# A change to a kernel

A Trainium2 kernel in raw Bass. Each change is traced through the code before it is run; then its result is given, and at the end why.

## The inputs

The reference program's inputs, by name, type and shape:

~~~text
L0_attn_x: float32 [4, 1024, 256]
L0_attn_Wq: float32 [256, 256]
L0_attn_bq: float32 [256]
L0_attn_Wk: float32 [256, 256]
L0_attn_bk: float32 [256]
L0_attn_Wv: float32 [256, 256]
L0_attn_bv: float32 [256]
L0_attn_Wo: float32 [256, 256]
L0_attn_bo: float32 [256]
L0_ffn_Wr: float32 [32, 256]
L0_ffn_U: float32 [32, 256, 16]
L0_ffn_V: float32 [32, 16, 256]
L0_ffn_attr: float32 [32, 32]
L0_ffn_Wa: float32 [1, 32]
L1_attn_Wq: float32 [256, 256]
L1_attn_Wk: float32 [256, 256]
L1_attn_Wv: float32 [256, 256]
L1_attn_Wo: float32 [256, 256]
L1_ffn_weight: float32 [256, 256]
L1_ffn_gamma: float32 [256]
L1_ffn_beta: float32 [256]
L1_ffn_ln_weight: float32 [256]
L1_ffn_ln_bias: float32 [256]
~~~

## The kernel

This version passes the check below. Parts that the changes do not touch are left out, as marked.

~~~python
import concourse.bass as bass
from concourse import mybir
from contextlib import ExitStack
import numpy as np
F32 = mybir.dt.float32
BF16 = mybir.dt.bfloat16
ALU = mybir.AluOpType
ACT = mybir.ActivationFunctionType
AX = mybir.AxisListType
P = 128
B, T, D = 4, 1024, 256
HEADS, DH = 16, 16
NT = T // P
KC = D // P
GH = 4
NG = HEADS // GH
SLOTS, RANK = 32, 16
FF = SLOTS * RANK
FC = FF // P
VA = DH + 1
HC = P // DH
EPS = 1e-5
Q_PARTS = (0, 0, 1, 0, 2, 1)
K_PARTS = (0, 1, 0, 2, 0, 1)
KR = len(Q_PARTS) * DH
KM = KR + 3
BIG = 3.0e38
SCALE = (1.0 / np.sqrt(DH), 1.0 / np.sqrt(T))
def max_units():
    out = []
    for qb in range(NT):
        for seg in range(1 if qb < 4 else 2):
            w = 512 if seg == 0 and qb >= 4 else (qb % 4 + 1) * P
            n = min(512 // w, GH)
            if qb == 0:
                n = 2
            out += [(seg, qb, j, n, w, seg == 1 or qb < 4) for j in range(0, GH, n)]
    return out
def exp_units():
    out = []
    for kb in range(NT):
        n = 1 if kb < 4 else (2 if kb < 6 else 4)
        out += [(kb, j, n) for j in range(0, GH, n)]
    return out
MAXU, EXPU = max_units(), exp_units()
NMX, NEX = len(MAXU), len(EXPU)
COPY_AT = 2
def unit_cols(kb, n):
    return (T - kb * P) * n
# ... lines 50 to 58 left out
        for u, (kb, j, _) in enumerate(EXPU):
# ... lines 60 to 104 left out
        bank = free[-2] + hop
# ... lines 106 to 113 left out
        start, _, queue, cost = min(options, key=lambda o: (max(o[0], pe), o[1]))
# ... lines 115 to 132 left out
ST_RANK, PV_RANK, MX_RANK = 3, 4, 2
ORDER = attention_order()
USES = [("max", 0, i) for i in range(NMX)] + [s for s in ORDER if s[0] in ("max", "rows", "out")]
PLACE = {use: i for i, use in enumerate(USES)}
RING_TURN = len(PLACE)
assert RING_TURN % 2 == 0 and NEX % 2 == 0
EARLY = 12
def share(i, n, first=0):
    return range(first + (NMX - first) * i // n, first + (NMX - first) * (i + 1) // n)
WITH_FF = 16
def share_ff(i):
    return range(WITH_FF * i // NT, WITH_FF * (i + 1) // NT)
NW = 2 * 2 * KC
LATE = 2
def chunk(c):
    return "qk"[c % 2], c // 4, c // 2 % 2
# ... lines 149 to 175 left out
class Signal:
    def __init__(self, sem, per, turns=1, credit=0, step=1):
        self.sem, self.per, self.turns, self.credit, self.step = sem, per, turns, credit, step
    def count(self, when, n):
        past = when.past(self.per * self.turns * self.step)
        return past + (when.turn * self.per + n + self.credit) * self.step
class Moment:
    def __init__(self, eng, seq, turn=0, kept=None):
        self.eng, self.seq, self.turn = eng, seq, turn
        self.kept = {} if kept is None else kept
    def at(self, turn):
        return Moment(self.eng, self.seq, turn, self.kept)
    def past(self, rise):
        if self.seq is None:
            return 0
        if rise not in self.kept:
            self.kept[rise] = self.eng.snap(self.seq * rise)
        return self.kept[rise]
def wait_apart(eng, sem, count, spare):
    eng.wait_ge(sem, count)
    eng.sem_inc(spare, 1)
class Chain:
    def __init__(self, eng, mark, turn):
        self.eng, self.mark, self.turn, self.n = eng, mark, turn, 0
    def __call__(self, instruction):
        self.n += 1
        instruction.then_inc(self.mark.sem, 1)
        self.eng.wait_ge(self.mark.sem, self.mark.count(self.turn, self.n))
    def close(self):
        assert self.n == self.mark.per, (self.n, self.mark.per)
def build(nc, a, out):
    ctx = ExitStack()
    nc.disable_value_cache = True
    with ctx:
        def sb(name, shape, dt=F32):
            return ctx.enter_context(nc.sbuf_tensor(name, shape, dt))
        def sem(name):
            return ctx.enter_context(nc.semaphore(name))
        QS = sb("QS", [P, HEADS * T], BF16)
        KS = sb("KS", [P, HEADS * T], BF16)
        PTb = sb("PTb", [P, 2 * GH * T])
        PT = PTb[:, :].rearrange("p (s h q) -> p s h q", s=2, h=GH)
# ... lines 218 to 226 left out
        RA = sb("RA", [P, 6144])
        parts = RA[:, :].bitcast(BF16).rearrange("p (i k o q) -> p i k o q", i=3, k=2, o=KC)
        OT = RA[:, 0:T]
# ... lines 230 to 248 left out
        nmT = sb("nmT", [P, P], BF16)
        stats = sb("stats", [P, NT, 6])
        mv = sb("mv", [P, NT, 2])
        rstd = sb("rstd", [P, NT])
        veps = sb("veps", [P, NT])
        std = sb("std", [P, NT])
        sc = later_v[:, 0:NT * SLOTS].rearrange("p (n s) -> p n s", n=NT)
        top8 = sb("top8", [P, NT, 8])
        pre = later_v[:, 512:1536].rearrange("p (i n s) -> p i n s", i=2, n=NT)
        r1 = later_v[:, 256:512].rearrange("p (n s) -> p n s", n=NT)
        r2 = sb("r2", [P, NT, SLOTS])
        rc = sb("rc", [P, 6, NT])
        awb = sb("awb", [P, SLOTS])
        ident = sb("ident", [P, P])
        identb = sb("identb", [P, P], BF16)
        negmask = sb("negmask", [P, P], BF16)
        negmaskT = sb("negmaskT", [P, P], BF16)
        strict = sb("strict", [P, P])
        ones = sb("ones", [P, P])
        w = {n: sb("w_" + n, [P, KC, D]) for n in
             ("q0", "k0", "v0", "o0", "q1", "k1", "v1", "o1", "f1")}
        w_r = sb("w_r", [P, KC, SLOTS])
        w_u = sb("w_u", [P, KC, FF])
        w_v = sb("w_v", [P, FC, D])
        cos = sb("cos", [P, T])
        sin = sb("sin", [P, T])
        bcol = sb("bcol", [P, 2, KC])
        lncol = sb("lncol", [P, 2, KC])
        brow = sb("brow", [P, 4, D])
        attrT = sb("attrT", [SLOTS, SLOTS])
        waB = sb("waB", [SLOTS, P])
        wmax = sb("wmax", [P, 2])
        ST = ctx.enter_context(nc.psum_tensor("ST", [P, 2048], F32))
        MX = ctx.enter_context(nc.psum_tensor("MX", [P, 1024], F32))
        O = ctx.enter_context(nc.psum_tensor("O", [P, 1024], F32))
        w_in = {n: sem("w_in_" + n) for n in ("first", "qk", "rest")}; const_ok = sem("const_ok"); pool_c = sem("pool_c")
        spare = sem("spare")
        x_in = Signal(sem("x_in"), 1, step=16)
        y_out = Signal(sem("y_out"), 2, credit=1, step=16)
# ... lines 288 to 295 left out
        normed2 = Signal(sem("normed2"), NT)
        biased = [Signal(sem(f"biased{l}"), 1) for l in range(2)]
        part1 = Signal(sem("part1"), NW, turns=2)
        rest1 = Signal(sem("rest1"), NW, turns=2)
        part2 = Signal(sem("part2"), NW, turns=2)
        part3 = Signal(sem("part3"), NW, turns=2)
        proj_ok = Signal(sem("proj_ok"), NW, turns=2)
        stacked = [Signal(sem(f"stacked{o}"), 12, turns=2, step=16) for o in range(KC)]
        suffix_ok = Signal(sem("suffix_ok"), 6)
        max_full = Signal(sem("max_full"), RING_TURN, turns=2)
        max_free = Signal(sem("max_free"), RING_TURN, turns=2, credit=2)
        negmax_parts = Signal(sem("negmax_parts"), 1, turns=2 * NG)
        negmax_in = Signal(sem("negmax_in"), 1, turns=2 * NG, credit=1, step=16)
        st_full = Signal(sem("st_full"), NEX, turns=2 * NG)
        exp_done = Signal(sem("exp_done"), NEX, turns=2 * NG, credit=2)
        pv_done = Signal(sem("pv_done"), NT, turns=2 * NG, credit=NT)
        o_copied = Signal(sem("o_copied"), 2, turns=2 * NG, credit=2)
        clip_ready = Signal(sem("clip_ready"), 1, turns=NG)
        e_ready = Signal(sem("e_ready"), 1, turns=NG)
        ev_ready = Signal(sem("ev_ready"), 1, turns=NG)
        ln_chain = [Signal(sem(f"ln_chain{l}"), n) for l, n in enumerate((8, 16))]
        root = [Signal(sem(f"root{l}"), l + 1) for l in range(2)]
        moe_chain = Signal(sem("moe_chain"), MOE_STEPS)
        ff_chain = Signal(sem("ff_chain"), NT // 2)
        m_chain = [Signal(sem(f"m_chain{l}"), n, turns=NG) for l, n in enumerate((4, 5))]
        o_chain = [Signal(sem(f"o_chain{l}"), n, turns=NG) for l, n in enumerate((2, 4))]
        def slot_of(l, name):
            s = names[l].index(name) % 4
            return ST[:, s * 512:(s + 1) * 512]
        def full_count(l, b, name):
            return unit_full[l].sem, unit_full[l].count(b, names[l].index(name) + 1)
        def free_count(l, b, name):
            i = names[l].index(name)
            c = US[l][i][1]
            return unit_free[l, c].sem, unit_free[l, c].count(b, sum(e == c for _, e in US[l][:i + 1]))
        def bank_of(use):
            i = PLACE[use] % 2
            return MX[:, i * 512:(i + 1) * 512]
        block = ctx.enter_context(nc.Block())
        consts = {n: ap for n, ap in a.items()}
        loads = {n: 0 for n in w_in}
        @block.sync
        def _(sp):
            def load(stage, dst, src):
                sp.dma_start(dst, src).then_inc(w_in[stage], 16)
                loads[stage] += 1
            def load_weight(stage, n):
                load(stage, w[n][:, :, :], a["w_" + n].rearrange("(c p) n -> p c n", p=P))
            def load_x(seq):
                sp.dma_start(x0, seq.rearrange("o (n p) d -> p (o n) d", p=P)).then_inc(x_in.sem, 16)
            load("first", attrT[:, :], a["attrT"])
            load("first", waB[:, :], a["waB"])
            load_x(a["x"][0:1])
            load_weight("first", "f1")
            for i, n in enumerate(("bv", "bo", "gamma", "beta")):
                load("first", brow[:, i, :], a[n].rearrange("(o n) -> o n", o=1).broadcast_to([P, D]))
            load("first", lncol[:, :, :], a["lncol"])
            load_weight("qk", "q0")
            load_weight("qk", "k0")
            load("qk", bcol[:, :, :], a["bcol"])
            load("qk", cos[:, :], a["cos"])
            load("qk", sin[:, :], a["sin"])
            load("rest", w_r[:, :, :], a["w_r"].rearrange("(c p) n -> p c n", p=P))
            for n in ("v0", "o0", "q1", "k1", "v1", "o1"):
                load_weight("rest", n)
                if n == "v0":
                    load("rest", w_u[:, :, :], a["w_u"].rearrange("(c p) n -> p c n", p=P))
                    load("rest", w_v[:, :, :], a["w_v"].rearrange("(c p) n -> p c n", p=P))
            for sig in (y_out, negmax_in, unit_free[0, "act"], unit_free[0, "dve"], unit_free[1, "act"], unit_free[1, "dve"]):
                sp.sem_inc(sig.sem, sig.credit * sig.step)
            with sp.Fori(0, B) as seq:
                b = Moment(sp, seq)
                for l in range(2):
                    turn = b.at(l)
                    if l == 0:
                        sp.wait_ge(biased[0].sem, biased[0].count(b, 1))
                    for ot in range(KC):
                        sp.wait_ge(part3.sem, part3.count(turn, NW // 2 * (ot + 1)))
                        sp.wait_ge(part2.sem, part2.count(turn, NW // 2 * (ot + 1)))
                        sp.wait_ge(part1.sem, part1.count(turn, NW // 2 * (ot + 1)))
                        for term in range(len(Q_PARTS)):
                            for stack, kind, which in ((QS, 0, Q_PARTS), (KS, 1, K_PARTS)):
                                sp.dma_start(stack[term * DH:(term + 1) * DH, ot * HC * T:(ot + 1) * HC * T],
                                             parts[:, which[term], kind, ot, :]).then_inc(stacked[ot].sem, 16)
                    for g in range(NG):
                        sp.wait_ge(max_free.sem, max_free.count(turn, PLACE["rows", g] + 1))
                        sp.dma_start(QS[KR:KM, g * GH * T:(g + 1) * GH * T], nmT[0:3 * GH * NT, :]).then_inc(negmax_in.sem, 16)
                        if (l, g) == (1, 1):
                            sp.wait_ge(st_full.sem, st_full.count(b.at(NG), NEX))
                            load_x(a["x"][1:B + 1][bass.ds(seq, 1)])
                for half in range(2):
                    s, v = free_count(1, b, ("wo", NT // 4 * (half + 1) - 1))
                    sp.wait_ge(s, v)
                    sp.dma_start(out[bass.ds(seq, 1), half * (T // 2):(half + 1) * (T // 2)]
                                 .rearrange("o (n p) d -> p (o n) d", p=P),
                                 y[:, half * (NT // 2):(half + 1) * (NT // 2)]).then_inc(y_out.sem, 16)
            sp.wait_ge(y_out.sem, 16 * (2 * B + y_out.credit))
        W_IN = {n: 16 * c for n, c in loads.items()}
        @block.gpsimd
        def _(pool):
            for t, v in ((ident, 0.0), (identb, 0.0), (negmask, 0.0), (negmaskT, 0.0), (strict, 1.0), (ones, 1.0)):
                pool.memset(t[:, :], v).then_inc(pool_c, 1)
            pool.memset(floor[:, :, :], 0.0).then_inc(pool_c, 1)
            pool.wait_ge(pool_c, 7)
            for t in (ident, identb):
                pool.affine_select(out=t[:, :], in_=t[:, :], compare_op=ALU.not_equal, fill=1.0, base=0,
                                   pattern=[[-1, P]], channel_multiplier=1).then_inc(const_ok, 1)
            pool.affine_select(out=negmask[:, :], in_=negmask[:, :], compare_op=ALU.is_ge, fill=-BIG, base=0,
                               pattern=[[-1, P]], channel_multiplier=1).then_inc(const_ok, 1)
            pool.affine_select(out=negmaskT[:, :], in_=negmaskT[:, :], compare_op=ALU.is_ge, fill=-BIG, base=0,
                               pattern=[[1, P]], channel_multiplier=-1).then_inc(const_ok, 1)
            pool.affine_select(out=strict[:, :], in_=strict[:, :], compare_op=ALU.is_gt, fill=0.0, base=0,
                               pattern=[[-1, P]], channel_multiplier=1).then_inc(const_ok, 1)
            pool.affine_select(out=floor[:, :, :], in_=floor[:, :, :], compare_op=ALU.is_gt, fill=-BIG, base=T - 1,
                               pattern=[[0, GH], [-P, NT]], channel_multiplier=-1).then_inc(const_ok, 1)
            pool.wait_ge(const_ok, 6)
            pool.memset(KS[KR:KM, :], 1.0).then_inc(const_ok, 1)
            pool.wait_ge(const_ok, 7)
            pool.memset(Vaug[:, :], 1.0).then_inc(const_ok, 1)
            pool.wait_ge(wmx, 1)
            pool.partition_all_reduce(wmax[:, 1:2], wmax[:, 0:1], P, bass.bass_isa.ReduceOp.max).then_inc(wmx_all, 1)
            with pool.Fori(0, B) as seq:
                b = Moment(pool, seq)
                for l in range(2):
                    turn = b.at(l)
                    pool.wait_ge(normed[l].sem, normed[l].count(b, NT))
                    if l == 0:
                        pool.wait_ge(unit_free[1, "dve"].sem, unit_free[1, "dve"].count(b, 0))
                    bias = brow[:, 1 if l == 0 else 3, :].unsqueeze(1).broadcast_to([P, NT, D])
                    pool.tensor_tensor(x[:, :, :], x0 if l == 0 else x[:, :, :], bias, ALU.add).then_inc(biased[l].sem, 1)
                    def first_rest(c):
                        kind, ot, hf = c % 2, c // 4, c // 2 % 2
                        if c >= 2:
                            pool.wait_ge(part3.sem, part3.count(turn, c - 1))
                        pool.wait_ge(part1.sem, part1.count(turn, c + 1))
                        pool.tensor_tensor(rest[:, c % 2, :], proj[:, c % 2, :], parts[:, 0, kind, ot, hf * 512:(hf + 1) * 512],
                                           ALU.subtract).then_inc(rest1.sem, 1)
                    def third_part(c):
                        kind, ot, hf = c % 2, c // 4, c // 2 % 2
                        dst = parts[:, :, kind, ot, hf * 512:(hf + 1) * 512]
                        pool.wait_ge(part2.sem, part2.count(turn, c + 1))
                        pool.tensor_tensor(dst[:, 2, :], rest[:, c % 2, :], dst[:, 1, :],
                                           ALU.subtract).then_inc(part3.sem, 1)
                    for c in range(NW // 2 + 1):
                        if c < NW // 2:
                            first_rest(c)
                        if c >= 1:
                            third_part(c - 1)
                    for c in range(NW // 2, NW):
                        first_rest(c)
                        third_part(c)
                    if l == 1:
                        pool.wait_ge(*free_count(1, b, ("v", NT // 2 - 1)))
                        Vt = Vaug[:, :].rearrange("p (n c) -> p n c", n=NT)
                        for n in range(5, -1, -1):
                            prev = Vt[:, 7, :] if n == 5 else suffix[:, n + 1, :]
                            if n < 5:
                                pool.wait_ge(suffix_ok.sem, suffix_ok.count(b, 5 - n))
                            pool.tensor_tensor(suffix[:, n, :], prev, Vt[:, n + 1, :], ALU.add).then_inc(suffix_ok.sem, 1)
                    for g in range(NG):
                        gl = b.at(g)
                        if l == 1:
                            pool.wait_ge(e_ready.sem, e_ready.count(gl, 1))
                            pool.wait_ge(*free_count(1, b, ("later", 0)))
                            if g == 0:
                                pool.wait_ge(stacked[1].sem, stacked[1].count(turn, 2 * len(Q_PARTS)))
                            if g:
                                pool.wait_ge(max_free.sem, max_free.count(turn, PLACE["out", g - 1, 1] + 1))
                            pool.tensor_tensor(
                                ev.rearrange("p (c v) -> p c v", v=VA),
                                later_v[:, g * GH * NT * VA:(g + 1) * GH * NT * VA].rearrange("p (c v) -> p c v", v=VA),
                                e_all[:, g * GH * NT:(g + 1) * GH * NT].unsqueeze(2).broadcast_to([P, GH * NT, VA]),
                                ALU.mult).then_inc(ev_ready.sem, 1)
        CONST_OK = 8
        @block.scalar
        def _(act):
            act.wait_ge(wz, 1)
            act.activation(awb[:, :], ST[:, 0:SLOTS], ACT.Exp, scale=-1.0).then_inc(wz_e, 1)
            act.sem_inc(exp_done.sem, exp_done.credit)
            act.sem_inc(o_copied.sem, o_copied.credit)
            def sqrt(l, when, k):
                act.wait_ge(ln_chain[l].sem, ln_chain[l].count(when, 8 * k + 3))
                act.activation(std[:, :], veps[:, :], ACT.Sqrt).then_inc(root[l].sem, 1)
            sqrt(0, Moment(act, None), 0)
            with act.Fori(0, B) as seq:
                b = Moment(act, seq)
                for l in range(2):
                    turn = b.at(l)
                    free = unit_free[l, "act"].sem
                    if l == 1:
# ... lines 486 to 490 left out
                    def first_part(c):
                        kind, ot, hf = c % 2, c // 4, c // 2 % 2
                        act.wait_ge(proj_ok.sem, proj_ok.count(turn, c + 1))
                        act.activation(parts[:, 0, kind, ot, hf * 512:(hf + 1) * 512], proj[:, c % 2, :],
                                       ACT.Copy).then_inc(part1.sem, 1)
                    def second_part(c):
                        kind, ot, hf = c % 2, c // 4, c // 2 % 2
                        act.wait_ge(rest1.sem, rest1.count(turn, c + 1))
                        act.activation(parts[:, 1, kind, ot, hf * 512:(hf + 1) * 512], rest[:, c % 2, :],
                                       ACT.Copy).then_inc(part2.sem, 1)
# ... lines 501 to 535 left out
                    def copy_rest(g):
                        act.wait_ge(pv_done.sem, pv_done.count(b.at(l * NG + g), NT))
                        act.activation(OT[:, 512:T], O[:, 512:T], ACT.Copy).then_inc(o_copied.sem, 1)
                    for g in range(NG):
# ... lines 540 to 544 left out
                        for u, (kb, j, n) in enumerate(EXPU):
# ... lines 546 to 552 left out
                            act.activation(PT[:, kb % 2, j:j + n, 0:wd], src, ACT.Exp,
                                           scale=float(SCALE[l])).then_inc(exp_done.sem, 1)
                            if g and u == COPY_AT - 1:
                                copy_rest(g - 1)
# ... lines 557 to 567 left out
        def _(dve):
            def moments(link, src, first=0):
                for n in range(first, NT - 1):
                    dve.bn_stats(stats[:, n, :], src[:, n, :])
                link(dve.bn_stats(stats[:, NT - 1, :], src[:, NT - 1, :]))
                wait_apart(dve, link.mark.sem, link.mark.count(link.turn, link.n), spare)
                for n in range(NT - 1):
                    dve.bn_aggr(mv[:, n, :], stats[:, n, :])
                link(dve.bn_aggr(mv[:, NT - 1, :], stats[:, NT - 1, :]))
                link(dve.tensor_scalar(veps[:, :], mv[:, :, 1], EPS, None, ALU.add))
            def normalise(link, roots, src, dst, sig):
                dve.wait_ge(*roots)
                link(dve.reciprocal(rstd[:, :], std[:, :]))
                link(dve.tensor_tensor(std[:, :], rstd[:, :], rstd[:, :], ALU.mult))
                link(dve.tensor_tensor(std[:, :], std[:, :], veps[:, :], ALU.mult))
                link(dve.tensor_scalar(std[:, :], std[:, :], -0.5, 1.5, ALU.mult, ALU.add))
                link(dve.tensor_tensor(rstd[:, :], rstd[:, :], std[:, :], ALU.mult))
                for n in range(NT):
                    dve.tensor_scalar(dst[:, n, :], src[:, n, :], mv[:, n, 0:1], rstd[:, n:n + 1],
                                      ALU.subtract, ALU.mult).then_inc(sig.sem, 1)
            def input_moments(when):
                link = Chain(dve, ln_chain[0], when)
                dve.wait_ge(x_in.sem, x_in.count(when, 1))
                moments(link, x0)
                return link
            def normalise_input(link):
                normalise(link, (root[0].sem, root[0].count(link.turn, 1)), x0, xn0, normed[0])
                link.close()
            dve.wait_ge(wz_e, 1)
            wc = [0]
            def wlink(ins):
                wc[0] += 1
                ins.then_inc(wchain, 1)
                dve.wait_ge(wchain, wc[0])
            wlink(dve.tensor_scalar(awb[:, :], awb[:, :], 1.0, None, ALU.add))
# ... lines 603 to 605 left out
            dve.wait_ge(w_in["first"], W_IN["first"])
            dve.tensor_reduce(wmax[:, 0:1], w["f1"][:, :, :], AX.XY, ALU.max, apply_absolute_value=True).then_inc(wmx, 1)
            wlink(dve.tensor_scalar(scratch, w["f1"][:, :, :], 0.0, None, ALU.is_lt))
            wlink(dve.tensor_scalar(w["f1"][:, :, :], w["f1"][:, :, :], 0.0, None, ALU.is_gt))
# ... lines 610 to 612 left out
            wlink(dve.tensor_scalar(brow[:, 2, :], brow[:, 2, :], wmax[:, 1:2], None, ALU.mult))
            dve.wait_ge(const_ok, CONST_OK)
            dve.sem_inc(max_free.sem, max_free.credit)
            with dve.Fori(0, B) as seq:
                b = Moment(dve, seq)
                for l in range(2):
# ... lines 619 to 627 left out
                    def project(c):
# ... lines 629 to 634 left out
                        if l == 0:
                            dve.scalar_tensor_tensor(rope_a[:, c % 2, :], slot_of(0, (name, ot, hf)),
                                                     bcol[:, kind, ot:ot + 1], cos[:, tok], ALU.add, ALU.mult)
                            for to, at in ((0, P // 2), (P // 2, 0)):
                                half = slice(at, at + P // 2)
                                ins = dve.scalar_tensor_tensor(rope_b[to:to + P // 2, c % 2, :],
                                                               slot_of(0, (name, ot, hf))[half, :],
                                                               bcol[half, kind, ot:ot + 1], sin[half, tok],
                                                               ALU.add, ALU.mult)
                            ins.then_inc(free, 1)
                            dve.wait_ge(*free_count(0, b, (name, ot, hf)))
                            dve.tensor_tensor(proj[:, c % 2, :], rope_a[:, c % 2, :], rope_b[:, c % 2, :],
                                              ALU.add).then_inc(proj_ok.sem, 1)
                        else:
                            dve.tensor_copy(proj[:, c % 2, :], slot_of(1, (name, ot, hf))).then_inc(free, 1)
                            dve.wait_ge(*free_count(1, b, (name, ot, hf)))
                            dve.sem_inc(proj_ok.sem, 1)
                    for c in range(NW // 2):
                        project(c)
# ... lines 654 to 663 left out
                    for i in range(NT // 2):
                        dve.wait_ge(*full_count(l, b, ("v", i)))
                        dst = Vaug[:, :].rearrange("p (n h c) -> p n h c", n=NT, h=HEADS)[:, 2 * i:2 * i + 2, :, 0:DH]
                        src = slot_of(l, ("v", i)).rearrange("p (n h c) -> p n h c", n=2, h=HEADS)
                        for n in range(2):
                            if l == 0:
                                ins = dve.tensor_tensor(dst[:, n], src[:, n],
                                                        brow[:, 0, :].rearrange("p (h c) -> p h c", h=HEADS), ALU.add)
                            else:
                                ins = dve.tensor_copy(dst[:, n], src[:, n])
                        ins.then_inc(free, 1)
                    def arrived(use):
                        dve.wait_ge(max_full.sem, max_full.count(turn, PLACE[use] + 1))
                        return bank_of(use)
                    def row_maxima(g, i):
                        seg, qb, j, n, wd, _ = MAXU[i]
                        if i == 0 and g:
                            dve.wait_ge(negmax_parts.sem, negmax_parts.count(b.at(l * NG + g - 1), 1))
                        bank = arrived(("max", g, i))[:, 0:n * wd].rearrange("p (h k) -> p h k", h=n)
                        dst = mxa[:, j:j + n, qb:qb + 1] if seg == 0 else mxb[:, j:j + n, qb - 4:qb - 3]
                        dve.tensor_reduce(dst, bank, AX.X, ALU.max).then_inc(max_free.sem, 1)
                    def split_maxima(g):
                        dve.wait_ge(max_free.sem, max_free.count(turn, PLACE["max", g, NMX - 1] + 1))
                        m = Chain(dve, m_chain[l], b.at(g))
                        m(dve.tensor_tensor(mxa[:, :, 4:8], mxa[:, :, 4:8], mxb[:, :, :], ALU.max))
                        flat = mxa[:, :, :].rearrange("p h n -> p (h n)")
                        if l == 1:
                            m(dve.tensor_tensor(mxa[:, :, :], mxa[:, :, :], floor[:, :, :], ALU.max))
                            dve.tensor_scalar(e_all[:, g * GH * NT:(g + 1) * GH * NT], flat, -1.0, 0.0,
                                              ALU.mult, ALU.min).then_inc(clip_ready.sem, 1)
                        m(dve.tensor_scalar(nmp[:, 0, :], flat, -1.0, None, ALU.mult))
                        m(dve.scalar_tensor_tensor(mrest[:, :], flat, -1.0, nmp[:, 0, :], ALU.mult, ALU.subtract))
                        m(dve.tensor_copy(nmp[:, 1, :], mrest[:, :]))
                        dve.tensor_tensor(nmp[:, 2, :], mrest[:, :], nmp[:, 1, :], ALU.subtract).then_inc(negmax_parts.sem, 1)
                        m.close()
                    def send_maxima(g):
                        bank = arrived(("rows", g)).bitcast(BF16)
                        dve.wait_ge(negmax_in.sem, negmax_in.count(b.at(l * NG + g), 0))
                        dve.tensor_copy(nmT[0:3 * GH * NT, :], bank[0:3 * GH * NT, 0:P]).then_inc(max_free.sem, 1)
                    o_links = {}
                    def outputs(g, t):
                        c = o_links.setdefault(g, Chain(dve, o_chain[l], b.at(g)))
                        last = ("out", g, 0) if t else ("out", g - 1, 1)
                        if g or t:
                            dve.wait_ge(max_free.sem, max_free.count(turn, PLACE[last] + 1))
                        src = arrived(("out", g, t)).rearrange("p (n h c) -> p n h c", n=4, h=GH)
                        if l == 1:
                            if t == 0:
                                dve.wait_ge(ev_ready.sem, ev_ready.count(b.at(g), 1))
                            add = ev.rearrange("p (h n c) -> p n h c", h=GH, n=NT)[:, 4 * t:4 * t + 4]
                            for n in range(3):
                                dve.tensor_tensor(num[:, n], src[:, n, :, 0:VA], add[:, n], ALU.add)
                            c(dve.tensor_tensor(num[:, 3], src[:, 3, :, 0:VA], add[:, 3], ALU.add))
                            src = num
                        c(dve.reciprocal(rec[:, :, :], src[:, :, :, DH]))
                        dst = attn[:, 4 * t:4 * t + 4, g * GH * DH:(g + 1) * GH * DH]
                        for n in range(4):
                            ins = dve.tensor_tensor(dst[:, n].rearrange("p (h c) -> p h c", h=GH), src[:, n, :, 0:DH],
                                                    rec[:, n, :].unsqueeze(2).broadcast_to([P, GH, DH]), ALU.mult)
                        ins.then_inc(max_free.sem, 1)
                        if t:
                            c.close()
                    def ring_use(use):
                        if use[0] == "max":
                            row_maxima(use[1], use[2])
                            if use[2] == NMX - 1:
                                split_maxima(use[1])
                        elif use[0] == "rows":
                            send_maxima(use[1])
                        else:
                            outputs(use[1], use[2])
                    if l == 0:
                        moe = Chain(dve, moe_chain, b)
                        def early(i):
                            for k in range(EARLY * i // 5, EARLY * (i + 1) // 5):
                                row_maxima(0, k)
# ... lines 740 to 783 left out
                        for n in range(NT + 2):
# ... lines 785 to 794 left out
                            if n >= 2:
# ... lines 796 to 799 left out
                                dve.tensor_tensor(x[:, m, :], slot_of(0, ("ffn", m))[:, 0:D], x[:, m, :],
                                                  ALU.add).then_inc(free, 1)
                            if n < LATE:
                                project(NW - LATE + n)
                            for k in share(2 * n + 1, 2 * NT + 4, EARLY):
                                row_maxima(0, k)
                    else:
                        ff = Chain(dve, ff_chain, b)
                        for i in range(NT // 2):
# ... lines 809 to 813 left out
                            dve.tensor_tensor(x[:, 2 * i:2 * i + 2, :], psum, x[:, 2 * i:2 * i + 2, :],
                                              ALU.add).then_inc(free, 1)
                            for k in share_ff(2 * i):
                                row_maxima(0, k)
# ... lines 818 to 833 left out
                    if l == 1:
                        dve.wait_ge(st_full.sem, st_full.count(b.at(NG + 1), NEX))
                        normalise_input(next_link)
                    for i in range(NT // 2):
                        dve.wait_ge(*full_count(l, b, ("wo", i)))
                        dst = x if l == 0 else y
                        dve.tensor_tensor(dst[:, 2 * i:2 * i + 2, :], slot_of(l, ("wo", i)).rearrange("p (n d) -> p n d", n=2),
                                          x[:, 2 * i:2 * i + 2, :], ALU.add).then_inc(free, 1)
                        if l == 0 and i:
                            dve.wait_ge(*free_count(0, b, ("wo", i - 1)))
# ... lines 844 to 846 left out
        def _(pe):
            pe.wait_ge(w_in["first"], W_IN["first"])
            pe.matmul(ST[:, 0:SLOTS], waB[:, :], attrT[:, :], start=True, stop=True).then_inc(wz, 1)
            pe.wait_ge(wz_e, 1)
            pe.wait_ge(const_ok, CONST_OK)
            pe.wait_ge(w_in["qk"], W_IN["qk"])
            pe.sem_inc(pv_done.sem, pv_done.credit)
            with pe.Fori(0, B) as seq:
                b = Moment(pe, seq)
                for l in range(2):
                    turn = b.at(l)
                    full = unit_full[l].sem
                    L = str(l)
                    def unit(name):
                        i = names[l].index(name)
                        if i % NB4[l] >= 4:
                            pe.wait_ge(*free_count(l, b, names[l][i - 4]))
                        return slot_of(l, name)
                    def transposes(kind, src, i):
                        bank = unit((kind, i))
                        for c in range(KC):
                            for n in range(2):
                                mm = pe.transpose(bank[:, (2 * c + n) * P:(2 * c + n + 1) * P],
                                                  src[:, 2 * i + n, c * P:(c + 1) * P], ident[:, :])
                        mm.then_inc(full, 1)
                    def accumulate(dst, pairs):
                        for i, (lhsT, rhs) in enumerate(pairs):
                            mm = pe.matmul(dst, lhsT, rhs, start=(i == 0), stop=(i == len(pairs) - 1))
                        return mm
                    def tokens(weight, n):
                        return [(xT[:, c, n * P:(n + 1) * P], weight[:, c, :]) for c in range(KC)]
                    def wait_stacks(o):
                        pe.wait_ge(stacked[o].sem, stacked[o].count(turn, 2 * len(Q_PARTS)))
                    def bank_for(use):
                        pe.wait_ge(max_free.sem, max_free.count(turn, PLACE[use] - 1))
                        return bank_of(use)
                    def max_unit(g, i):
                        seg, qb, j, n, wd, diag = MAXU[i]
                        bank = bank_for(("max", g, i))
                        for k in range(n):
                            h = (g * GH + j + k) * T
                            q, c = h + qb * P, h + seg * 512
                            mm = pe.matmul(bank[:, k * wd:(k + 1) * wd], QS[0:KR, q:q + P], KS[0:KR, c:c + wd],
                                           start=True, stop=not diag)
                            if diag:
                                mm = pe.matmul(bank[:, (k + 1) * wd - P:(k + 1) * wd], identb[:, :], negmask[:, :], start=False, stop=True)
                        mm.then_inc(max_full.sem, 1)
                    if l == 0:
                        pe.wait_ge(unit_free[1, "dve"].sem, unit_free[1, "dve"].count(b, 0))
                    for i in range(NT // 2):
                        pe.wait_ge(normed[l].sem, normed[l].count(b, 2 * i + 2))
                        transposes("xT", xn0 if l == 0 else xn, i)
                    def project(c):
                        kind, ot, hf = chunk(c)
                        if ot == 0 and kind == "q":
                            pe.wait_ge(*free_count(l, b, ("xT", 2 * hf + 1)))
                        accumulate(unit((kind, ot, hf)),
                                   [(w[kind + L][:, i, ot * P:(ot + 1) * P], xT[:, i, hf * 512:(hf + 1) * 512])
                                    for i in range(KC)]).then_inc(full, 1)
                    for c in range(NW // 2):
                        project(c)
                    if l == 0:
                        pe.wait_ge(w_in["rest"], W_IN["rest"])
                        pe.wait_ge(wchain, WCHAIN)
                        bank = unit(("router", 0))
                        for n in range(NT):
                            mm = accumulate(bank[:, n * SLOTS:(n + 1) * SLOTS], tokens(w_r, n))
                        mm.then_inc(full, 1)
                    for i in range(NT // 2):
                        bank = unit(("v", i))
                        for n in range(2):
                            mm = accumulate(bank[:, n * D:(n + 1) * D], tokens(w["v" + L], 2 * i + n))
                        mm.then_inc(full, 1)
                    if l == 0:
                        for c in range(NW // 2, NW - LATE):
                            project(c)
                        for n in range(NT + 2):
# ... lines 924 to 931 left out
                            if 1 <= n <= NT:
# ... lines 933 to 935 left out
                                for c in range(FC):
                                    mm = pe.transpose(bank[:, c * P:(c + 1) * P], gh[:, m % 2, c * P:(c + 1) * P], ident[:, :])
                                mm.then_inc(full, 1)
                            if n >= 2:
                                m = n - 2
# ... lines 941 to 947 left out
                    else:
# ... lines 949 to 951 left out
                        for i in range(NT // 2):
                            pe.wait_ge(*free_count(1, b, ("x2T", i)))
                            bank = unit(("ffn", i))
                            for n in range(2):
                                t0 = (2 * i + n) * P
                                mm = accumulate(bank[:, n * D:(n + 1) * D],
                                                [(x2T[:, c, t0:t0 + P], w["f1"][:, c, :]) for c in range(KC)])
                            mm.then_inc(full, 1)
                            if i == 0:
                                wait_stacks(0)
# ... lines 962 to 968 left out
                        for n in range(NT - 1, -1, -1):
                            bank = unit(("later", n))[:, 0:HEADS * VA]
                            pairs = [(strict[:, :], Vt[:, n, :])]
                            if n == 6:
                                pairs += [(ones[:, :], Vt[:, 7, :])]
                            elif n < 6:
                                pe.wait_ge(suffix_ok.sem, suffix_ok.count(b, 6 - n))
                                pairs += [(ones[:, :], suffix[:, n, :])]
                            accumulate(bank, pairs).then_inc(full, 1)
                            for k in share(NT - 1 - n, NT, WITH_FF):
                                max_unit(0, k)
                    if l == 0:
                        pe.wait_ge(*free_count(0, b, ("v", NT // 2 - 1)))
                    def transpose_maxima(g):
                        bank = bank_for(("rows", g)).bitcast(BF16)
                        pe.wait_ge(negmax_parts.sem, negmax_parts.count(b.at(l * NG + g), 1))
                        pe.transpose(bank[0:3 * GH * NT, 0:P], nmp[:, :, :].rearrange("p a c -> p (a c)"),
                                     identb[:, :]).then_inc(max_full.sem, 1)
                    def st_unit(g, u):
                        kb, j, n = EXPU[u]
                        wd = T - kb * P
                        pe.wait_ge(exp_done.sem, exp_done.count(b.at(l * NG + g), u - 1))
                        for k in range(n):
                            h = (g * GH + j + k) * T + kb * P
                            o = (u % 2) * 1024 + k * (wd if n != 2 else 512)
                            for q0 in range(0, wd, 512):
                                qw = min(512, wd - q0)
                                mm = pe.matmul(ST[:, o + q0:o + q0 + qw], KS[0:KM, h:h + P], QS[0:KM, h + q0:h + q0 + qw],
                                               start=True, stop=q0 > 0)
                                if q0 == 0:
                                    mm = pe.matmul(ST[:, o:o + P], identb[:, :], negmaskT[:, :], start=False, stop=True)
                        mm.then_inc(st_full.sem, 1)
                    def pv(g, kb, half):
                        G = b.at(l * NG + g)
                        last = max(i for i, e in enumerate(EXPU) if e[0] == kb)
                        pe.wait_ge(exp_done.sem, exp_done.count(G, last + 1))
                        if kb == 0:
                            pe.wait_ge(o_copied.sem, o_copied.count(G, half - 1))
                        q0, q1 = max(kb * P, half * 512), (half + 1) * 512
                        for j in range(GH):
                            v0 = (kb * HEADS + g * GH + j) * VA
                            mm = pe.matmul(O[32 * j:32 * j + VA, q0:q1], Vaug[:, v0:v0 + VA],
                                           PT[:, kb % 2, j, q0 - kb * P:q1 - kb * P],
                                           start=(kb == 0), stop=(kb == 4 * half + 3), tile_position=(0, 32 * j))
                        if half:
                            mm.then_inc(pv_done.sem, 1)
                    def turn_outputs(g, t):
                        bank = bank_for(("out", g, t))
                        pe.wait_ge(o_copied.sem, o_copied.count(b.at(l * NG + g), t + 1))
                        for n in range(4):
                            mm = pe.transpose(bank[:, n * P:(n + 1) * P], OT[:, (4 * t + n) * P:(4 * t + n + 1) * P], ident[:, :])
                        mm.then_inc(max_full.sem, 1)
                    run = {"st": st_unit, "pv": pv, "max": max_unit, "rows": transpose_maxima, "out": turn_outputs}
                    def step(kind, *what):
                        run[kind](*what)
# ... lines 1024 to 1027 left out
                    for what in ORDER:
                        if what[0] == "st" and what[2] == 0:
                            pe.wait_ge(negmax_in.sem, negmax_in.count(b.at(l * NG + what[1]), 1))
                        step(*what)
                    pe.wait_ge(max_free.sem, max_free.count(turn, RING_TURN))
                    for i in range(NT // 2 + 1):
                        if i < NT // 2:
                            transposes("aT", attn, i)
                        if i >= 1:
                            m = i - 1
                            pe.wait_ge(*free_count(l, b, ("aT", m)))
                            bank = unit(("wo", m))
                            for n in range(2):
                                t0 = (2 * m + n) * P
                                mm = accumulate(bank[:, n * D:(n + 1) * D],
                                                [(attnT[:, c, t0:t0 + P], w["o" + L][:, c, :]) for c in range(KC)])
                            mm.then_inc(full, 1)
WCHAIN = 7
MOE_EXP_AT = 16
MOE_STEPS = 27
def tables():
    half = DH // 2
    inv = (np.float32(1.0) / np.power(np.float32(10000.0), np.arange(half, dtype=np.float32) / np.float32(half))).astype(np.float32)
    freqs = np.arange(T, dtype=np.float32)[None, :] * inv[:, None]
    cos = np.repeat(np.cos(freqs), HC, axis=0).astype(np.float32)
    sin = np.repeat(np.sin(freqs), HC, axis=0).astype(np.float32)
    return np.concatenate([cos, cos]), np.concatenate([sin, -sin])
def columns(*vectors):
    return np.stack([v.reshape(KC, P).T for v in vectors], axis=1)
def kernel(**inputs):
# ... lines 1058 to 1062 left out
    arrays = {
# ... lines 1064 to 1074 left out
        "attrT": i["L0_ffn_attr"].T, "waB": np.tile(i["L0_ffn_Wa"].T, (1, P)),
# ... lines 1076 to 1080 left out
    for n, v in arrays.items():
        v = np.ascontiguousarray(v)
        feeds[f"in_{n}"] = v
        aps[n] = nc.dram_tensor(f"in_{n}", v.shape, mybir.dt.from_np(v.dtype), kind="ExternalInput").ap()
    out = nc.dram_tensor("out", (B, T, D), F32, kind="ExternalOutput").ap()
# ... lines 1086 to 1089 left out
~~~

## The check

Each version is built for the chip and then run in the instruction-level simulator with its race detector on. The run must end, and the outputs must be finite and agree with the reference within bounds. A version can fail by a data race, a semaphore race, a deadlock, NaN or inf, wrong values, a read of memory that it has not written, or a refusal by the build. The simulator fills memory that was never written with NaN and refuses most reads of bytes that still belong to an earlier tile.

## Change 1, to the kernel above

~~~diff
--- before.py
+++ after.py
@@ -262,7 +262,6 @@
         ident = sb("ident", [P, P])
         identb = sb("identb", [P, P], BF16)
         negmask = sb("negmask", [P, P], BF16)
-        negmaskT = sb("negmaskT", [P, P], BF16)
         strict = sb("strict", [P, P])
         ones = sb("ones", [P, P])
         w = {n: sb("w_" + n, [P, KC, D]) for n in
@@ -308,6 +307,7 @@
         negmax_in = Signal(sem("negmax_in"), 1, turns=2 * NG, credit=1, step=16)
         st_full = Signal(sem("st_full"), NEX, turns=2 * NG)
         exp_done = Signal(sem("exp_done"), NEX, turns=2 * NG, credit=2)
+        cut = Signal(sem("cut"), NT, turns=2 * NG)
         pv_done = Signal(sem("pv_done"), NT, turns=2 * NG, credit=NT)
         o_copied = Signal(sem("o_copied"), 2, turns=2 * NG, credit=2)
         clip_ready = Signal(sem("clip_ready"), 1, turns=NG)
@@ -393,24 +393,22 @@
         W_IN = {n: 16 * c for n, c in loads.items()}
         @block.gpsimd
         def _(pool):
-            for t, v in ((ident, 0.0), (identb, 0.0), (negmask, 0.0), (negmaskT, 0.0), (strict, 1.0), (ones, 1.0)):
+            for t, v in ((ident, 0.0), (identb, 0.0), (negmask, 0.0), (strict, 1.0), (ones, 1.0)):
                 pool.memset(t[:, :], v).then_inc(pool_c, 1)
             pool.memset(floor[:, :, :], 0.0).then_inc(pool_c, 1)
-            pool.wait_ge(pool_c, 7)
+            pool.wait_ge(pool_c, 6)
             for t in (ident, identb):
                 pool.affine_select(out=t[:, :], in_=t[:, :], compare_op=ALU.not_equal, fill=1.0, base=0,
                                    pattern=[[-1, P]], channel_multiplier=1).then_inc(const_ok, 1)
             pool.affine_select(out=negmask[:, :], in_=negmask[:, :], compare_op=ALU.is_ge, fill=-BIG, base=0,
                                pattern=[[-1, P]], channel_multiplier=1).then_inc(const_ok, 1)
-            pool.affine_select(out=negmaskT[:, :], in_=negmaskT[:, :], compare_op=ALU.is_ge, fill=-BIG, base=0,
-                               pattern=[[1, P]], channel_multiplier=-1).then_inc(const_ok, 1)
             pool.affine_select(out=strict[:, :], in_=strict[:, :], compare_op=ALU.is_gt, fill=0.0, base=0,
                                pattern=[[-1, P]], channel_multiplier=1).then_inc(const_ok, 1)
             pool.affine_select(out=floor[:, :, :], in_=floor[:, :, :], compare_op=ALU.is_gt, fill=-BIG, base=T - 1,
                                pattern=[[0, GH], [-P, NT]], channel_multiplier=-1).then_inc(const_ok, 1)
+            pool.wait_ge(const_ok, 5)
+            pool.memset(KS[KR:KM, :], 1.0).then_inc(const_ok, 1)
             pool.wait_ge(const_ok, 6)
-            pool.memset(KS[KR:KM, :], 1.0).then_inc(const_ok, 1)
-            pool.wait_ge(const_ok, 7)
             pool.memset(Vaug[:, :], 1.0).then_inc(const_ok, 1)
             pool.wait_ge(wmx, 1)
             pool.partition_all_reduce(wmax[:, 1:2], wmax[:, 0:1], P, bass.bass_isa.ReduceOp.max).then_inc(wmx_all, 1)
@@ -452,8 +450,16 @@
                             if n < 5:
                                 pool.wait_ge(suffix_ok.sem, suffix_ok.count(b, 5 - n))
                             pool.tensor_tensor(suffix[:, n, :], prev, Vt[:, n + 1, :], ALU.add).then_inc(suffix_ok.sem, 1)
+                    def cut_block(g, kb):
+                        last = max(i for i, e in enumerate(EXPU) if e[0] == kb)
+                        pool.wait_ge(exp_done.sem, exp_done.count(b.at(l * NG + g), last + 1))
+                        block = PT[:, kb % 2, :, 0:P]
+                        pool.affine_select(out=block, in_=block, compare_op=ALU.is_ge, fill=0.0, base=0,
+                                           pattern=[[0, GH], [1, P]], channel_multiplier=-1).then_inc(cut.sem, 1)
                     for g in range(NG):
                         gl = b.at(g)
+                        for kb in range(3):
+                            cut_block(g, kb)
                         if l == 1:
                             pool.wait_ge(e_ready.sem, e_ready.count(gl, 1))
                             pool.wait_ge(*free_count(1, b, ("later", 0)))
@@ -466,7 +472,9 @@
                                 later_v[:, g * GH * NT * VA:(g + 1) * GH * NT * VA].rearrange("p (c v) -> p c v", v=VA),
                                 e_all[:, g * GH * NT:(g + 1) * GH * NT].unsqueeze(2).broadcast_to([P, GH * NT, VA]),
                                 ALU.mult).then_inc(ev_ready.sem, 1)
-        CONST_OK = 8
+                        for kb in range(3, NT):
+                            cut_block(g, kb)
+        CONST_OK = 7
         @block.scalar
         def _(act):
             act.wait_ge(wz, 1)
@@ -994,14 +1002,11 @@
                             for q0 in range(0, wd, 512):
                                 qw = min(512, wd - q0)
                                 mm = pe.matmul(ST[:, o + q0:o + q0 + qw], KS[0:KM, h:h + P], QS[0:KM, h + q0:h + q0 + qw],
-                                               start=True, stop=q0 > 0)
-                                if q0 == 0:
-                                    mm = pe.matmul(ST[:, o:o + P], identb[:, :], negmaskT[:, :], start=False, stop=True)
+                                               start=True, stop=True)
                         mm.then_inc(st_full.sem, 1)
                     def pv(g, kb, half):
                         G = b.at(l * NG + g)
-                        last = max(i for i, e in enumerate(EXPU) if e[0] == kb)
-                        pe.wait_ge(exp_done.sem, exp_done.count(G, last + 1))
+                        pe.wait_ge(cut.sem, cut.count(G, kb + 1))
                         if kb == 0:
                             pe.wait_ge(o_copied.sem, o_copied.count(G, half - 1))
                         q0, q1 = max(kb * P, half * 512), (half + 1) * 512
~~~

### Trace

1. The diff, hunk by hunk.
 - The SBUF tensor `negmaskT` (128 bf16 per partition) goes.
 - A new semaphore `cut = Signal(sem("cut"), NT, turns=2 * NG)`, with no credit.
 - Pool setup: one memset and one `affine_select` fewer; the waits become `pool_c` 6, `const_ok` 5 and 6.
 - Pool loop: `cut_block` zeroes part of `PT[:, kb % 2, :, 0:P]`, for kb 0 to 2 before the `ev` work and 3 to 7 after it; `CONST_OK` becomes 7.
 - PE `st_unit`: the mask matmul goes and every score matmul has `stop=True`.
 - PE `pv`: the wait on `exp_done` becomes a wait on `cut`.

2. Setup counts. The memset tuple now has ident, identb, negmask, strict and ones, so 5, and floor makes 6: `wait_ge(pool_c, 6)` covers all. The selects are ident, identb, negmask, strict and floor: 5. The `KS` memset makes 6, `Vaug` makes 7. PE and DVE wait for `CONST_OK` = 7, which is reached exactly. No printed line still names `negmaskT`; `max_unit` uses `negmask`, which remains.

3. Is the new mask the right triangle? `pe.matmul(ST..., KS[0:KM, h:h + P], QS[...])` puts the key on the partition and the query on the free axis. Column 0 of the block is query kb*128 and partition 0 is key kb*128. The select keeps where q - p >= 0, with `pattern=[[0, GH], [1, P]]` and multiplier -1. That is the removed `negmaskT` condition, repeated over 4 heads. The view has shape [128, 4, 128] against pattern counts 4 and 128. Later queries in columns 128 and up need no mask. The fill is 0, as exp of -3e38 was, so the triangle matches in both layers.

4. Operand legality. `PTb` is fp32 SBUF by the default of `sb`. The Trainium skill's PSUM page says that GpSimd cannot touch PSUM; this operand is SBUF, so that rule is not met. Dim 0 covers 128 partitions and the later dims step within a row. The local name `block` in `cut_block` shadows the outer Block only inside that function, and its decorators are not affected.

5. Does the pool read PT after all four heads are written? EXPU has 4 units for each of kb 0 to 3, 2 each for kb 4 and 5, and 1 each for kb 6 and 7: 22 units. For kb=0 `last` = 3 and the wait is exp_done count 4; with credit 2 the value is 6 in the first turn. For kb=4 last=17, count 18; for kb=7 last=21, count 22. The turn is `l * NG + g`, with a rise of 22*8 per sequence, equal to the signal's definition. Each count includes every unit of its kb, so the ACT writes are ordered before the select.

6. Does PE read after the select? cut rises 8 per group, 64 per sequence. `cut.count(G, kb + 1)` is 1 at the first block, 8 at the last, 9 at the next group's first, and 64 at l=1, g=3, kb=7. Only the pool increments it, in program order kb 0 to 7 despite the split around `ev`. Both halves of pv wait for the same value. Later reads of off-diagonal columns are still ordered after exp through the pool's own wait.

7. Slot reuse. Can the exp for kb+2 overwrite slot kb%2 while the pool is still selecting? ACT's PT wait is in left-out lines; the increment it can rest on is `mm.then_inc(pv_done.sem, 1)` of pv half 1, and that matmul waited for cut kb+1. If that wait guarded PE's read before, it now follows the select too. Between two selects of one slot, kb and kb+2, stand pv(kb) and exp(kb+2). The Trainium skill's GPSIMD page warns that consecutive Pool instructions are no barrier between cores; the same partitions are served by the same core here, and the chain exp_done to cut intervenes as well.

8. Deadlock through the pool's order, layer 0. Before the cuts the pool does chunks 0 to 7, whose DVE projections and PE work are issued before the attention. Then 8 cuts per group each need only exp. ACT needs st_full and pv_done; PE needs cut. For kb=2, exp needs pv(0), which needs cut 1, already issued. No cycle appears.

9. Deadlock in layer 1. With cut 3 to 7 behind `ev`, pv(g,3) waits for the pool to pass `e_ready`, `later` 0, `stacked[1]` and `max_free` of ("out", g-1, 1). The later-V units are issued by PE before ORDER, and `stacked` depends on chunks finished earlier in the pool's program. For out(g-1,1): `copy_rest(g - 1)` runs in ACT at u == 1 of group g, while pv(g,3) needs exp units 12 to 15. So its data is ready long before. Whether ORDER puts that transpose ahead of pv(g,3) is in `attention_order`, left out; likewise the `e_ready` activation in ACT. `outputs(g-1, 1)` itself needs only group g-1's ev. The three cuts placed ahead let pv(g,0..2) run, so exp can reach kb=4. A cycle would need an out placed after pv(g,3), or e_ready after exp of kb=5; no printed line shows either.

10. Does the reverse hold, with ev late for DVE? `outputs(g, 0)` waits ev_ready(g). Its source is O's first half after pv(g,3,0), which comes after ev in the pool's order. Nothing that ev needs, as printed, waits for outputs(g,0).

11. PSUM groups without the mask matmul. Units of kb 6 put four 256-column scores into two banks. Each has `start=True, stop=True` and no second matmul, so clearing the bank's written bits for one head costs another nothing: no partial sum stays open. For kb=0, wd=1024 gives two matmuls in two banks, both of them single. `mm` is the last one, so st_full still follows every score.

12. Do the unmasked scores stay finite through Exp? The row maxima still cover only k <= q, because `max_unit` adds `negmask`. So s - m can be positive in the upper triangle. Row 0 has m = s00 alone. The scale is 0.25 in layer 0, so fp32 overflow needs s - m above about 350; in layer 1, scale 1/32 needs about 2800. After layer norm with ordinarily scaled weights, 16-wide dot products are far below that. The weight values come from left-out input code. Even an inf would be replaced by select, not multiplied, though a check on intermediate values could object. This remains a risk and not a shown failure.

13. Space and aliases. SBUF shrinks by 256 bytes per partition. PT's other uses are in left-out lines; any later writer ordered after pv's reads is ordered after the cut that pv waited on. For the tail, DVE's outputs(3,1) follow all pv, hence all cuts. The next layer's pool work comes later in its own program, behind its waits for `normed` and `part1`.

14. Weighing. The riskiest new access is the pool's in-place rewrite of PT between ACT and PE; it is closed by `pool.wait_ge(exp_done.sem, ...last + 1)` in front and `pe.wait_ge(cut.sem, cut.count(G, kb + 1))` behind. The remaining doubts are overflow of the unmasked exp, first, and the hidden position of out(g-1,1) in ORDER, second. Neither is shown by printed lines. The forecast is that the version will pass.

Verdict before the run: it passes the check (chance of passing: 72 in 100).

### Result

The version produced NaN or inf.

~~~text
NonfiniteError: dt.float32@ST_set:[[2048, 128], [1, 1024]]_acted has 35 nonfinite elements, 0.026702880859375%
~~~

## Trying a fix

Step 12 found it: 35 of the 128 by 1024 Exp results from `ST`, 0.0267%, are nonfinite, because future keys exceed a causal row maximum. The select comes too late. The diagonal scores need a cap at 0 before Exp; ScalarE can supply it without restoring the mask matmul.

~~~diff
--- before.py
+++ after.py
@@ -309,4 +309,5 @@
         exp_done = Signal(sem("exp_done"), NEX, turns=2 * NG, credit=2)
         cut = Signal(sem("cut"), NT, turns=2 * NG)
+        capped = Signal(sem("capped"), NEX, turns=2 * NG)
         pv_done = Signal(sem("pv_done"), NT, turns=2 * NG, credit=NT)
         o_copied = Signal(sem("o_copied"), 2, turns=2 * NG, credit=2)
@@ -559,6 +560,16 @@
                             step = wd if n != 2 else 512
                             src = tile[:, 0:n * step].rearrange("p (h q) -> p h q", h=n)[:, :, 0:wd]
-                            act.activation(PT[:, kb % 2, j:j + n, 0:wd], src, ACT.Exp,
-                                           scale=float(SCALE[l])).then_inc(exp_done.sem, 1)
+                            span = T - kb * P
+                            pitch = 512 if n == 2 else span
+                            base = (u % 2) * 1024
+                            scores = ST[:, base:base + n * pitch].rearrange("p (h q) -> p h q", h=n)
+                            act.activation(scores[:, :, 0:P], scores[:, :, 0:P], ACT.Relu,
+                                           scale=-1.0).then_inc(capped.sem, 1)
+                            if span > P:
+                                act.activation(PT[:, kb % 2, j:j + n, P:span], scores[:, :, P:span], ACT.Exp,
+                                               scale=float(SCALE[l]))
+                            act.wait_ge(capped.sem, capped.count(b.at(l * NG + g), u + 1))
+                            act.activation(PT[:, kb % 2, j:j + n, 0:P], scores[:, :, 0:P], ACT.Exp,
+                                           scale=-float(SCALE[l])).then_inc(exp_done.sem, 1)
                             if g and u == COPY_AT - 1:
                                 copy_rest(g - 1)
~~~

`Relu` with scale -1 followed by `Exp` with a negative scale gives exp(min(scaled score, 0)), at most 1. Valid scores are already at most 0 apart from rounding, and the pool still zeroes the future ones. `capped` rises 22 per group and orders the reread. New risks are one more semaphore, a PSUM write spanning two banks, and waits in left-out lines that are likely placed before the first activation. These weigh less than the closed overflow. Chance of passing: 80 in 100.

The patched version passed the check.

The pass confirms that capping the diagonal scores before `Exp` removes the nonfinite values and that the outputs stay within bounds; the patched version was not run on a chip. It cures the fault and keeps the pool's select and the missing mask matmul. It gives up one activation per unit for three, or two at kb 7, with a wait inside ScalarE. Placing the `Relu` after the waits for `ST` and `PT` guessed at left-out lines; no run tested the split alone.

## Why change 1 failed

The deciding rule comes from the code and the check together: a maximum taken over fewer keys than are exponentiated bounds only the keys it covers, and the check lists "NaN or inf" among the failures. `max_unit` adds `negmask`, so its maximum covers only k <= q. Before the change, the `negmaskT` matmul in `st_unit` pushed the other keys to -3e38 ahead of Exp.

On a chip, the infs lie only in the block that `cut_block` overwrites before pv, so the output is likely unharmed (not run).

The trace in hindsight. Step 12 had the mechanism: "s - m can be positive in the upper triangle". It then played it down with "After layer norm with ordinarily scaled weights, 16-wide dot products are far below that". No printed line bounds the scores; the weight scale was assumed. In layer 1 the maximum with `floor` also puts 0 under row 0's maximum, which the step's "Row 0 has m = s00 alone" missed. That does not bound the other 127 keys of the block either.

The step also treated an inf that the select replaces as a mere possible objection, though the check text lists NaN or inf as a failure, and step 14 still forecast a pass.

Step 3 found the final value 0 either way, but the position matters: the old mask bounded the input of Exp, the new one edits its output. The patched version bounds the input again and leaves the zeroing to the select. The recounted figures in steps 2, 5 and 6 (7, 22 units, 64) hold.

To carry over. When a causal mask moves from before Exp to after it, check that the subtracted row maximum covers every key still exponentiated, or that something else, such as a cap, bounds the input of Exp. A maximum over only the kept keys puts no upper bound on the discarded entries, which can then overflow.
